# A change to a kernel

A Trainium2 kernel in Tile for eight cores. Each change is traced through the code before it is run; then its result is given, and at the end why.

## The inputs

From the reference program:

~~~python
kernel_name = 'mk_adj_preln_d2_adj_512_86c548'
def setup_float32(seed: int = 0):
    np.random.seed(seed)
    _w = jnp.asarray
    def _rec_inputs():
        import jax
        import jax.numpy as jnp
        _gk = jax.random.key(0)
        x = -0.0003929 + 0.9999 * jax.random.normal(jax.random.fold_in(_gk, 1), (32, 512, 512), jnp.float32)
        _w = (1.0 + jnp.arange(512, dtype=jnp.float32)) ** -0.5
        _w = _w / _w.mean()
        _pij = jnp.clip(0.0078125 * _w[:, None] * _w[None, :], 0.0, 1.0)
        _a = jax.random.uniform(jax.random.fold_in(_gk, 2), (512, 512)) < _pij
        _a = jnp.logical_or(_a, jnp.eye(512, dtype=bool))
        _af = _a.astype(jnp.float32)
        _af = _af * jax.random.uniform(jax.random.fold_in(_gk, 3), (512, 512), jnp.float32, 0.05, 1)
        adj = _af
        return x, adj
    x, adj = _rec_inputs()
    def _L0_gnn_setup():
        import jax, jax.numpy as jnp
        import numpy as np
        B, N, D, O = (8, 4096, 512, 512)
        key = jax.random.key(0)
        k1, k2, k3, k4 = jax.random.split(key, 4)
        x = jax.random.normal(k1, (B, N, D), dtype=jnp.float32)
        adj = jax.random.uniform(k2, (N, N), dtype=jnp.float32)
        weight = jax.random.normal(k3, (D, O), dtype=jnp.float32) * 0.02
        bias = jax.random.normal(k4, (O,), dtype=jnp.float32) * 0.02
        return {'x': x, 'adj': adj, 'weight': weight, 'bias': bias}
    _L0_gnn_all = _L0_gnn_setup()
    _L0_gnn_in = {k: v for k, v in _L0_gnn_all.items() if k in ('weight', 'bias', )}
    del _L0_gnn_all
    def _L1_gnn_setup():
        import jax, jax.numpy as jnp
        import numpy as np
        B, N, D, H = (4, 2048, 512, 8)
        HD = D // H
        key = jax.random.key(0)
        ks = jax.random.split(key, 10)
        x = jax.random.normal(ks[0], (B, N, D), dtype=jnp.float32)
        adj = (jax.random.uniform(ks[1], (N, N)) < 0.1).astype(jnp.float32)
        s = 1.0 / np.sqrt(D)
        Wq = jax.random.normal(ks[2], (D, D), dtype=jnp.float32) * s
        Wk = jax.random.normal(ks[3], (D, D), dtype=jnp.float32) * s
        Wv = jax.random.normal(ks[4], (D, D), dtype=jnp.float32) * s
        Wo = jax.random.normal(ks[5], (D, D), dtype=jnp.float32) * s
        bq = jnp.zeros((D,), jnp.float32)
        bk = jnp.zeros((D,), jnp.float32)
        bv = jnp.zeros((D,), jnp.float32)
        bo = jnp.zeros((D,), jnp.float32)
        return {'x': x, 'adj': adj, 'Wq': Wq, 'bq': bq, 'Wk': Wk, 'bk': bk, 'Wv': Wv, 'bv': bv, 'Wo': Wo, 'bo': bo}
    _L1_gnn_all = _L1_gnn_setup()
    _L1_gnn_in = {k: v for k, v in _L1_gnn_all.items() if k in ('Wq', 'bq', 'Wk', 'bk', 'Wv', 'bv', 'Wo', 'bo', )}
    del _L1_gnn_all
    return {
        "x": x,
        "adj": adj,
        "L0_gnn_weight": _L0_gnn_in["weight"],
        "L0_gnn_bias": _L0_gnn_in["bias"],
        "L1_gnn_Wq": _L1_gnn_in["Wq"],
        "L1_gnn_bq": _L1_gnn_in["bq"],
        "L1_gnn_Wk": _L1_gnn_in["Wk"],
        "L1_gnn_bk": _L1_gnn_in["bk"],
        "L1_gnn_Wv": _L1_gnn_in["Wv"],
        "L1_gnn_bv": _L1_gnn_in["bv"],
        "L1_gnn_Wo": _L1_gnn_in["Wo"],
        "L1_gnn_bo": _L1_gnn_in["bo"],
    }
def setup_inputs():
    return {k: jnp.asarray(v).astype(jnp.bfloat16) for k, v in setup_float32(0).items()}
~~~

## The kernel

This version passes the check below.

~~~python
from concourse import mybir
from concourse.masks import make_identity
from concourse.libnrt import PhysicalAddress, get_dma_mask_from_physical, logical_to_physical_core_id
FP32 = mybir.dt.float32
BF16 = mybir.dt.bfloat16
ACT = mybir.ActivationFunctionType
ALU = mybir.AluOpType
AX = mybir.AxisListType
P = 128
T = 4
N = 512
H = 8
HD = 64
NB = 4
EPS = 1e-5
def input_shard_spec():
    return {"x": (("core_a", "core_b", "hbm"), None, None)}
def kernel(tc, ins, outs):
    from contextlib import ExitStack
    nc = tc.nc
    x, adj, out = ins["x"], ins["adj"], outs[0]
    with ExitStack() as stack:
        pool = lambda name, bufs, **k: stack.enter_context(tc.tile_pool(name=name, bufs=bufs, **k))
        const = pool("const", 1)
        one = pool("one", 1)
        work = pool("work", 2)
        small = pool("small", 3)
        ppool = pool("pp", 12)
        xpool = pool("xx", 3)
        psS = stack.enter_context(tc.psum_pool(name="psS", bufs=2))
        psM = stack.enter_context(tc.psum_pool(name="psM", bufs=3))
        psO = stack.enter_context(tc.psum_pool(name="psO", bufs=1))
        xs = [const.tile([P, T, N], BF16, name=f"xt{b}") for b in range(NB)]
        x_v = [x[b, :, :].rearrange("(t p) d -> p t d", p=P) for b in range(NB)]
        adj_n = const.tile([P, T, N], BF16, name="adj_n")
        adj_v = adj[:, :].rearrange("(t p) m -> p t m", p=P)
        W = {}
        def load_w(k, eng):
            w = const.tile([P, T, N], BF16, name="w_" + k)
            eng.dma_start(out=w[:], in_=ins[k][:, :].rearrange("(t p) o -> p t o", p=P))
            W[k] = w
        x_tile = lambda t, eng: eng.dma_start(out=xs[0][:, t, :], in_=x_v[0][:, t, :])
        x_tile(0, nc.sync)
        x_tile(2, nc.scalar)
        x_tile(1, nc.sync)
        x_tile(3, nc.scalar)
        nc.sync.dma_start(out=adj_n[:, 0:2, :], in_=adj_v[:, 0:2, :])
        nc.scalar.dma_start(out=adj_n[:, 2:4, :], in_=adj_v[:, 2:4, :])
        b0 = const.tile([P, N], BF16, name="b0")
        load_w("L0_gnn_weight", nc.sync)
        nc.scalar.dma_start(out=b0[:], in_=ins["L0_gnn_bias"][:].partition_broadcast(P))
        load_w("L1_gnn_Wq", nc.sync)
        load_w("L1_gnn_Wk", nc.sync)
        load_w("L1_gnn_Wv", nc.sync)
        nc.sync.dma_start(out=xs[1][:], in_=x_v[1])
        load_w("L1_gnn_Wo", nc.sync)
        bo = const.tile([P, N], BF16, name="bo")
        nc.sync.dma_start(out=bo[:], in_=ins["L1_gnn_bo"][:].partition_broadcast(P))
        nc.sync.dma_start(out=xs[2][:], in_=x_v[2])
        nc.sync.dma_start(out=xs[3][:], in_=x_v[3])
        pid = nc.sync.partition_id()
        ident = const.tile([P, P], BF16, name="ident")
        make_identity(nc, ident[:])
        halves = const.tile([P, T], FP32, name="halves")
        nc.gpsimd.memset(halves[:], -0.5)
        bcol = const.tile([P, 3, T], BF16, name="bcol")
        for i, k in enumerate(("L1_gnn_bq", "L1_gnn_bk", "L1_gnn_bv")):
            nc.gpsimd.dma_start(out=bcol[:, i, :], in_=ins[k][:].rearrange("(t p) -> p t", p=P))
        bcf = const.tile([P, 3, T], FP32, name="bcf")
        zeros = const.tile([P, N], BF16, name="zeros")
        nc.vector.memset(zeros[:], 0.0)
        ones = const.tile([1, P], BF16, name="ones")
        nc.vector.memset(ones[:], 1.0)
        now = [0.0]
        pend = []
        seq = [0]
        def at(dt, fn):
            seq[0] += 1
            pend.append((now[0] + dt, seq[0], fn))
        def adv(dt):
            end = now[0] + dt
            while True:
                due = [e for e in pend if e[0] <= end]
                if not due:
                    break
                e = min(due, key=lambda e: e[:2])
                pend.remove(e)
                now[0] = max(now[0], e[0])
                e[2]()
            now[0] = end
        done = set()
        def need(*keys):
            for k in keys:
                while k not in done:
                    adv(0.1)
        def flush():
            while pend:
                adv(1.0)
        adjT = const.tile([P, T, N], BF16, name="adjT")
        ET = const.tile([P, T, N], BF16, name="ET")
        bo2 = const.tile([P, N], FP32, name="bo2")
        vaug = []
        for i in range(2):
            v = const.tile([P, T, H, HD + 1], BF16, name=f"vaug{i}")
            nc.gpsimd.memset(v[:, :, :, HD : HD + 1], 1.0)
            vaug.append(v)
        def transpose4(dst, src, evac):
            ps = psM.tile([P, T, P], BF16, name="mm")
            for c in range(T):
                nc.tensor.transpose(ps[:, c, :], src[:, c * P : (c + 1) * P], ident[:])
            adv(0.3)
            evac(dst, ps[:])
        def group(lhs, rhs, evac, i):
            ps = psM.tile([P, N], FP32, name="mm")
            for c in range(T):
                nc.tensor.matmul(ps[:], lhs(c, i), rhs(c), start=c == 0, stop=c == T - 1)
            adv(1.06)
            evac(i, ps)
        e_n = one.tile([P, T, N], BF16, name="e_n")
        m_n = xpool.tile([P, T, N], FP32, name="x2")
        nmxs = {}
        def mask_rows(t):
            amax = small.tile([P, 1], FP32, name="amax")
            nc.vector.tensor_reduce(out=amax[:], in_=adj_n[:, t, :], axis=AX.X, op=ALU.max)
            nc.vector.tensor_scalar(m_n[:, t, :], adj_n[:, t, :], -1.0, 1e9, ALU.add, ALU.mult)
            nmxs[t] = small.tile([P, 1], FP32, name="nmx", bufs=4)
            nc.vector.tensor_scalar(nmxs[t][:], amax[:], -1.0, -1e9, ALU.add, ALU.mult)
        def mask_exp(t):
            nc.scalar.activation(e_n[:, t, :], m_n[:, t, :], ACT.Exp, bias=nmxs[t][:])
        def mask_T(t):
            transpose4(ET[:, :, t * P : (t + 1) * P], e_n[:, t, :], nc.vector.tensor_copy)
        def make_bo2():
            bvb = const.tile([P, T, P], BF16, name="bvb")
            nc.vector.tensor_copy(bvb[:], bcol[:, 2, :].unsqueeze(2).to_broadcast([P, T, P]))
            group(
                lambda c, i: bvb[:, c, :],
                lambda c: W["L1_gnn_Wo"][:, c, :],
                lambda i, ps: nc.vector.tensor_tensor(bo2[:], ps[:], bo[:], ALU.add),
                0,
            )
        def ln_tile(src):
            st = small.tile([P, 6], FP32, name="st", bufs=8)
            mv = small.tile([P, 2], FP32, name="mv", bufs=8)
            nc.vector.bn_stats(st[:], src)
            nc.vector.bn_aggr(mv[:], st[:])
            ve = small.tile([P, 1], FP32, name="ve", bufs=8)
            nc.vector.tensor_scalar(ve[:], mv[:, 1:2], EPS, None, ALU.add)
            rs = small.tile([P, 1], FP32, name="rs", bufs=8)
            nc.gpsimd.tensor_tensor(rs[:], ve[:], halves[:, 0:1], ALU.pow)
            return mv, rs
        hs, xbs, yTs, hns, hTs, qs, ks, ys, oTs = ({} for _ in range(9))
        def tile_of(d, b, name, pool=None):
            if b not in d:
                d[b] = (pool or one).tile([P, T, N], BF16, name=name)
            return d[b]
        def ln1(b, t):
            xt = xs[b]
            h = tile_of(hs, b, "h", work)
            mv, rs = ln_tile(xt[:, t, :])
            nm = small.tile([P, 1], FP32, name="nm", bufs=8)
            def mid():
                nc.vector.scalar_tensor_tensor(nm[:], mv[:, 0:1], -1.0, rs[:], ALU.mult, ALU.mult)
            def fin():
                nc.scalar.activation(h[:, t, :], xt[:, t, :], ACT.Relu, scale=rs[:], bias=nm[:])
                done.add(("h", b, t))
            at(2.0, mid)
            at(3.4, fin)
        def add_b0(b, t):
            if t == 0:
                xbs[b] = xpool.tile([P, T, N], FP32, name="x2")
            nc.gpsimd.tensor_tensor(xbs[b][:, t, :], xs[b][:, t, :], b0[:], ALU.add)
        def add_bo2(b, t):
            nc.gpsimd.tensor_tensor(xbs[b][:, t, :], xbs[b][:, t, :], bo2[:], ALU.add)
        def yT_(b, i):
            yT = tile_of(yTs, b, "yT")
            need(*(("h", b, t) for t in range(T)))
            h = hs[b]
            group(lambda c, i: h[:, c, i * P : (i + 1) * P], lambda c: adjT[:, c, :], lambda i, ps: nc.scalar.copy(yT[:, i, :], ps[:]), i)
        def L0_(b, i):
            hn = tile_of(hns, b, "hn")
            xb, yT = xbs[b], yTs[b]
            def evac(i, ps):
                nc.vector.tensor_tensor(xb[:, i, :], ps[:], xb[:, i, :], ALU.add)
                mv, rs = ln_tile(xb[:, i, :])
                def fin():
                    nc.vector.tensor_scalar(hn[:, i, :], xb[:, i, :], mv[:, 0:1], rs[:], ALU.subtract, ALU.mult)
                    done.add(("hn", b, i))
                at(2.4, fin)
            group(lambda c, i: yT[:, c, i * P : (i + 1) * P], lambda c: W["L0_gnn_weight"][:, c, :], evac, i)
        def hT_(b, t):
            need(("hn", b, t))
            hT = tile_of(hTs, b, "hT")
            transpose4(hT[:, :, t * P : (t + 1) * P], hns[b][:, t, :], lambda d, s: nc.scalar.activation(d, s, ACT.Relu))
        def qk_(b, i, j, on_dve):
            z = tile_of((qs, ks)[j], b, "qT" if j == 0 else "kT", work)
            w = W["L1_gnn_Wq" if j == 0 else "L1_gnn_Wk"]
            hT = hTs[b]
            def evac(i, ps):
                if on_dve:
                    nc.vector.tensor_scalar(z[:, i, :], ps[:], bcf[:, j, i : i + 1], None, ALU.add)
                else:
                    nc.scalar.activation(z[:, i, :], ps[:], ACT.Identity, bias=bcf[:, j, i : i + 1])
            group(lambda c, i: w[:, c, i * P : (i + 1) * P], lambda c: hT[:, c, :], evac, i)
        def q_(b, i):
            qk_(b, i, 0, False)
        def k_(b, i):
            qk_(b, i, 1, False)
        def v_(b, i):
            v, hT = vaug[b % 2], hTs[b]
            group(
                lambda c, i: hT[:, c, i * P : (i + 1) * P],
                lambda c: W["L1_gnn_Wv"][:, c, :],
                lambda i, ps: nc.vector.tensor_copy(v[:, i, :, 0:HD], ps[:].rearrange("p (h d) -> p h d", h=H)),
                i,
            )
        def scores(b, s):
            hp, kt2 = s // 2, s % 2
            qT, kT = qs[b], ks[b]
            tiles = []
            for kt in (2 * kt2, 2 * kt2 + 1):
                ps = psS.tile([P, 2, N], FP32, name="S")
                for i in range(2):
                    sl = slice(i * HD, (i + 1) * HD)
                    nc.tensor.matmul(ps[:, i, :], kT[sl, hp, kt * P : (kt + 1) * P], qT[sl, hp, :], start=True, stop=True, tile_position=(i * HD, 0))
                tiles.append((kt, ps))
            adv(0.65)
            for n, (kt, ps) in enumerate(tiles):
                pe = work.tile([P, 2, N], BF16, name="pe", bufs=3)
                nc.scalar.activation(pe[:], ps[:], ACT.Exp, scale=0.125)
                pt = ppool.tile([P, 2, N], BF16, name="pt")
                pts.setdefault((b, hp), []).append(pt)
                def mult(pe=pe, pt=pt, kt=kt):
                    nc.vector.tensor_tensor(pt[:], pe[:], ET[:, kt, :].unsqueeze(1).to_broadcast([P, 2, N]), ALU.mult)
                    done.add(("p", b, hp, kt))
                at(1.2 + 0.95 * n, mult)
        def av(b, hd):
            need(*(("p", b, hd // 2, kt) for kt in range(T)))
            v, on, pt = vaug[b % 2], ons[b], pts[b, hd // 2]
            po = psO.tile([P, T, HD + 1], FP32, name="O")
            for qt in range(T):
                for kt in range(T):
                    nc.tensor.matmul(po[:, qt, :], pt[kt][:, hd % 2, qt * P : (qt + 1) * P], v[:, kt, hd, :], start=kt == 0, stop=kt == T - 1)
            adv(0.7)
            ri = small.tile([P, T, 1], FP32, name="ri")
            nc.vector.reciprocal(ri[:], po[:, :, HD : HD + 1])
            nc.vector.tensor_tensor(on[:, :, hd, :], po[:, :, 0:HD], ri[:].to_broadcast([P, T, HD]), ALU.mult)
        def av_half(b, hp, qh):
            need(*(("p", b, hp, kt, qh) for kt in range(T)))
            v, on, pt = vaug[b % 2], ons[b], pts[b, hp, qh]
            po = psO.tile([P, 2, 2, HD + 1], FP32, name="O")
            for i in range(2):
                for j in range(2):
                    for kt in range(T):
                        nc.tensor.matmul(
                            po[:, i, j, :], pt[kt // 2][:, i, kt % 2, j * P : (j + 1) * P], v[:, kt, 2 * hp + i, :], start=kt == 0, stop=kt == T - 1
                        )
            adv(0.7)
            ri = small.tile([P, 2, 2, 1], FP32, name="ri")
            nc.vector.reciprocal(ri[:], po[:, :, :, HD : HD + 1])
            nc.vector.tensor_tensor(
                on[:, 2 * qh : 2 * qh + 2, 2 * hp : 2 * hp + 2, :].rearrange("p q h d -> p h q d"),
                po[:, :, :, 0:HD],
                ri[:].to_broadcast([P, 2, 2, HD]),
                ALU.mult,
            )
        def scores_half(b, hp, qh):
            qT, kT = qs[b], ks[b]
            sets = []
            Q = N // 2
            for kt2 in range(2):
                ps = psS.tile([P, 2, 2, Q], FP32, name="S")
                for j in range(2):
                    kt = 2 * kt2 + j
                    for i in range(2):
                        sl = slice(i * HD, (i + 1) * HD)
                        nc.tensor.matmul(ps[:, i, j, :], kT[sl, hp, kt * P : (kt + 1) * P], qT[sl, hp, qh * Q : (qh + 1) * Q], start=True, stop=True, tile_position=(i * HD, 0))
                sets.append((kt2, ps))
            adv(0.65)
            for n, (kt2, ps) in enumerate(sets):
                pe = work.tile([P, 2, 2, Q], BF16, name="pe", bufs=3)
                nc.scalar.activation(pe[:], ps[:], ACT.Exp, scale=0.125)
                pt = ppool.tile([P, 2, 2, Q], BF16, name="pt")
                pts.setdefault((b, hp, qh), []).append(pt)
                def mult(pe=pe, pt=pt, kt2=kt2):
                    nc.vector.tensor_tensor(
                        pt[:], pe[:], ET[:, 2 * kt2 : 2 * kt2 + 2, qh * Q : (qh + 1) * Q].unsqueeze(1).to_broadcast([P, 2, 2, Q]), ALU.mult
                    )
                    for kt in (2 * kt2, 2 * kt2 + 1):
                        done.add(("p", b, hp, kt, qh))
                at(1.2 + 0.95 * n, mult)
        def oT_(b, t):
            oT = tile_of(oTs, b, "oT")
            transpose4(oT[:, :, t * P : (t + 1) * P], ons[b][:, t, :, :].rearrange("p h d -> p (h d)"), nc.scalar.copy)
        def Wo_(b, i):
            y = tile_of(ys, b, "y", work)
            oT, xb = oTs[b], xbs[b]
            group(
                lambda c, i: oT[:, c, i * P : (i + 1) * P],
                lambda c: W["L1_gnn_Wo"][:, c, :],
                lambda i, ps: nc.vector.tensor_tensor(y[:, i, :], ps[:], xb[:, i, :], ALU.add),
                i,
            )
        pieces = [(b, t, t + 2) for b in range(NB - 1) for t in (0, 2)] + [(NB - 1, t, t + 1) for t in range(T)]
        every = {(b, t0): nc.dram_tensor(f"every{b}_{t0}", [8, t1 - t0, P, N], BF16) for b, t0, t1 in pieces}
        phys_of = [[logical_to_physical_core_id(r, k, trn_type="TRN2") for r in range(128)] for k in range(2)]
        def send(b, t0, t1):
            y = ys[b]
            dst = every[b, t0]
            sem = cc.sems[pieces.index((b, t0, t1))]
            for arm in tc.SwitchCoreId([E.Pool], n=256):
                rank = arm.logical % 8
                target = phys_of[arm.node_id_4 & 1][arm.logical - rank]
                mask = get_dma_mask_from_physical(arm.pa.phys, target)
                if rank:
                    pa = PhysicalAddress.from_phys(target)
                    cc.remote_dma(
                        dst[rank, :, :, :].rearrange("t p d -> p t d"),
                        y[:, t0:t1, :],
                        remote_sem=sem,
                        pid=pa.pnc,
                        routing_id=pa.rid,
                        dma_engine_mask=mask,
                    )
                else:
                    cc.wait_entry_barrier(synchronizes=[])
                    total = 0
                    for k in range(1, 8):
                        total += bin(get_dma_mask_from_physical(phys_of[arm.node_id_4 & 1][arm.logical + k], target)).count("1")
                    cc.wait_inc(sem, total, acquire=[dst[:, :, :, :]])
            outv = out[:, :, :].rearrange("(r b) (t p) d -> b r t p d", b=NB, p=P)[b]
            nc.sync.dma_start(out=outv[0, t0:t1, :, :].rearrange("t p d -> p t d"), in_=y[:, t0:t1, :], cond=pid == 0)
            return dst, outv
        def store(b, t0, t1, sent):
            dst, outv = sent
            n = t1 - t0
            nc.sync.dma_start(
                out=outv[1:8, t0:t1, :, :].rearrange("r t p d -> r (t p d)"),
                in_=dst[1:8, :, :, :].rearrange("r t p d -> r (t p d)"),
                cond=pid == 0,
            )
        E = mybir.EngineType
        ons, pts = {}, {}
        n_ = lambda f, *idx: [(f, 1, i) for i in idx]
        b_ = lambda f, *idx: [(f, 0, i) for i in idx]
        p_ = lambda f, *idx: [(f, -1, i) for i in idx]
        cc = stack.enter_context(
            tc.collective(replica_groups=[list(range(8))], shared_outs=[e[:, :, :, :] for e in every.values()], sems=len(pieces))
        )
        def ship(b, t0, t1):
            sent = send(b, t0, t1)
            store(b, t0, t1, sent)
        def S_(b, i):
            scores(b, i)
        def av_(b, hd):
            av(b, hd)
        def ln1_(b, i):
            ln1(b, i)
        def x0_(b, i):
            add_b0(b, i)
        def x2_(b, i):
            add_bo2(b, i)
        def ship_(b, i):
            at(0.8, lambda: ship(b, i, i + 2))
        def bo2_(b, i):
            if b == 0:
                make_bo2()
        def window(b, plan):
            for f, d, i in plan:
                if 0 <= b + d < NB:
                    f(b + d, i)
        PLAN = (
            p_(av_, 6) + b_(v_, 0) + b_(S_, 0) + n_(x0_, 0) + b_(v_, 1, 2) + p_(av_, 7) + b_(v_, 3)
            + b_(S_, 1) + b_(bo2_, 0) + n_(x0_, 1) + b_(q_, 1) + p_(oT_, 0, 1) + b_(x2_, 0, 1) + b_(k_, 1) + p_(oT_, 2, 3)
            + b_(S_, 2) + n_(x0_, 2) + b_(av_, 0) + p_(Wo_, 0, 1) + p_(ship_, 0) + b_(q_, 2) + b_(x2_, 2, 3)
            + b_(S_, 3) + n_(x0_, 3) + b_(av_, 1) + b_(k_, 2) + n_(yT_, 0, 1)
            + b_(S_, 4) + [(ln1_, 2, 0)] + b_(av_, 2) + n_(yT_, 2, 3) + b_(q_, 3)
            + b_(S_, 5) + [(ln1_, 2, 1)] + b_(av_, 3) + b_(k_, 3) + n_(L0_, 0, 1)
            + b_(S_, 6) + [(ln1_, 2, 2)] + b_(av_, 4) + n_(L0_, 2, 3)
            + b_(S_, 7) + [(ln1_, 2, 3)] + b_(av_, 5) + n_(hT_, 0, 1) + p_(Wo_, 2) + n_(hT_, 2, 3) + p_(Wo_, 3) + p_(ship_, 2)
            + n_(q_, 0) + n_(k_, 0)
        )
        FIRST = [(ln1_, 1, i) for i in range(T)]
        def hS(b, i):
            scores_half(b, i % T, i // T)
        def avA(b, hp):
            av_half(b, hp, 0)
        def avB(b, hp):
            av_half(b, hp, 1)
        def tail_(b, i):
            at(0.8, lambda: ship(b, i, i + 1))
        LAST = (
            p_(av_, 6) + b_(v_, 0) + b_(hS, 0) + b_(x2_, 0, 1) + b_(q_, 1) + p_(av_, 7) + b_(k_, 1)
            + b_(v_, 1) + b_(hS, 1) + b_(x2_, 2, 3) + b_(v_, 2) + p_(oT_, 0, 1) + b_(v_, 3) + p_(oT_, 2, 3) + p_(Wo_, 0)
            + b_(avA, 0) + p_(Wo_, 1) + p_(ship_, 0) + b_(q_, 2) + b_(k_, 2)
            + p_(Wo_, 2) + b_(hS, 2) + b_(avA, 1) + p_(Wo_, 3) + p_(ship_, 2) + b_(q_, 3) + b_(k_, 3)
            + b_(hS, 3) + b_(avA, 2) + b_(hS, 4) + b_(avA, 3) + b_(hS, 5) + b_(oT_, 0, 1) + b_(avB, 0)
            + b_(Wo_, 0) + b_(tail_, 0) + b_(hS, 6) + b_(Wo_, 1) + b_(tail_, 1) + b_(avB, 1)
            + b_(hS, 7) + b_(avB, 2, 3) + b_(oT_, 2, 3)
            + b_(Wo_, 2) + b_(tail_, 2) + b_(Wo_, 3) + b_(tail_, 3)
        )
        def dummy(n):
            ps = psM.tile([P, N], FP32, name="mm")
            for _ in range(n):
                nc.tensor.matmul(ps[:], zeros[:, 0:P], zeros[:], start=True, stop=True)
        def startup():
            h = tile_of(hs, 0, "h", work)
            yT = tile_of(yTs, 0, "yT")
            hn = tile_of(hns, 0, "hn")
            x2 = xbs[0] = xpool.tile([P, T, N], FP32, name="x2")
            def chain(src, relu):
                st = [small.tile([P, 6], FP32, name="st", bufs=8) for _ in range(T)]
                mv = [small.tile([P, 2], FP32, name="mv", bufs=8) for _ in range(T)]
                ve = [small.tile([P, 1], FP32, name="ve", bufs=8) for _ in range(T)]
                rs = [small.tile([P, 1], FP32, name="rs", bufs=8) for _ in range(T)]
                nm = [small.tile([P, 1], FP32, name="nm", bufs=8) for _ in range(T)]
                for t in range(T + 2):
                    if t < T:
                        nc.vector.bn_stats(st[t][:], src(t))
                        nc.vector.bn_aggr(mv[t][:], st[t][:])
                        nc.vector.tensor_scalar(ve[t][:], mv[t][:, 1:2], EPS, None, ALU.add)
                        nc.gpsimd.tensor_tensor(rs[t][:], ve[t][:], halves[:, 0:1], ALU.pow)
                    u = t - 1
                    if 0 <= u < T:
                        nc.vector.scalar_tensor_tensor(nm[u][:], mv[u][:, 0:1], -1.0, rs[u][:], ALU.mult, ALU.mult)
                        relu(u, rs[u][:], nm[u][:])
            dummy(12)
            for t in range(T):
                ps = psM.tile([P, T, P], BF16, name="mm")
                for c in range(T):
                    nc.tensor.transpose(ps[:, c, :], adj_n[:, t, c * P : (c + 1) * P], ident[:])
                if t < 2:
                    nc.scalar.copy(adjT[:, :, t * P : (t + 1) * P], ps[:])
                else:
                    at(0, lambda t=t, ps=ps: nc.vector.tensor_copy(adjT[:, :, t * P : (t + 1) * P], ps[:]))
            chain(
                lambda t: xs[0][:, t, :],
                lambda t, rs, nm: nc.scalar.activation(h[:, t, :], xs[0][:, t, :], ACT.Relu, scale=rs, bias=nm),
            )
            adv(0)
            for t in range(T):
                mask_rows(t)
            pss = [psS.tile([P, 2, N], FP32, name="S") for _ in range(2)]
            for c in range(T):
                for i in range(T):
                    nc.tensor.matmul(pss[i // 2][:, i % 2, :], h[:, c, i * P : (i + 1) * P], adjT[:, c, :], start=c == 0, stop=c == T - 1)
            for i in range(T):
                (nc.vector.tensor_copy if i % 2 else nc.scalar.copy)(yT[:, i, :], pss[i // 2][:, i % 2, :])
            for t in range(T):
                mask_exp(t)
            l0 = [psM.tile([P, N], FP32, name="mm") for _ in range(2)]
            l0s = psS.tile([P, 2, N], FP32, name="S")
            l0 = [l0[0][:], l0[1][:], l0s[:, 0, :], l0s[:, 1, :]]
            for i in range(T):
                nc.tensor.matmul(l0[i], ident[:], xs[0][:, i, :], start=True, stop=False)
                nc.tensor.matmul(l0[i], ones[:], b0[0:1, :], start=False, stop=False)
                for c in range(T):
                    nc.tensor.matmul(l0[i], yT[:, c, i * P : (i + 1) * P], W["L0_gnn_weight"][:, c, :], start=False, stop=c == T - 1)
            chain(
                lambda t: l0[t],
                lambda t, rs, nm: nc.scalar.activation(hn[:, t, :], l0[t], ACT.Relu, scale=rs, bias=nm),
            )
            for t in range(T):
                done.add(("hn", 0, t))
            nc.vector.tensor_copy(bcf[:], bcol[:])
            for t in range(T):
                mask_T(t)
                nc.vector.tensor_copy(x2[:, t, :], l0[t])
                hT_(0, t)
            q_(0, 0)
            k_(0, 0)
        with tc.manual_schedule(engines={E.PE, E.DVE, E.Activation, E.Pool}):
            startup()
            for b in range(NB):
                ons[b] = work.tile([P, T, H, HD], BF16, name="on")
                if b == 0:
                    plan = list(PLAN)
                    marks = [k for k, e in enumerate(plan) if e[0] is S_][:T]
                    for t, k in reversed(list(enumerate(marks))):
                        plan.insert(k + 1, FIRST[t])
                    window(b, plan)
                else:
                    window(b, PLAN if b < NB - 1 else LAST)
            flush()
~~~

## The check

Each version is built for the chip and then run in the instruction-level simulator with its race detector on. The run must end, and the outputs must be finite and agree with the reference within bounds. A version can fail by a data race, a semaphore race, a deadlock, NaN or inf, wrong values, a read of memory that it has not written, or a refusal by the build. The simulator fills memory that was never written with NaN and refuses most reads of bytes that still belong to an earlier tile. Tile gives a tile its slot at its first write; tiles of one tag take their slots in the order in which the code first writes them, while other ready work may be reordered; a deadlock over slots is found when the kernel is built. The race detector takes semaphore waits and drains, with what follows from them, as order. Queue order serves between TensorE's matmuls and transposes, except in the row-tile case below; on another engine it does not order a compute instruction's write after an earlier compute instruction's read, whatever the distance. It also counts as data races, when nothing orders them, two engines on one PSUM bank and 32-partition quadrant, reads included; two matmuls from different row tiles of one tiling mode into one bank and quadrant; and two Pool instructions in which different Q7 cores both read or both write the same 16 partitions, the cores being counted from each operand's start partition. A wait on an engine's compute instruction covers its earlier compute instructions. Most reads of SBUF or PSUM bytes last written under another tensor's name are refused, padding included.

## Change 1, to the kernel above

~~~diff
--- before.py
+++ after.py
@@ -129,24 +129,25 @@
             nc.scalar.activation(e_n[:, t, :], m_n[:, t, :], ACT.Exp, bias=nmxs[t][:])
         def mask_T(t):
             transpose4(ET[:, :, t * P : (t + 1) * P], e_n[:, t, :], nc.vector.tensor_copy)
+        bvb = const.tile([P, T, P], BF16, name="bvb")
         def make_bo2():
-            bvb = const.tile([P, T, P], BF16, name="bvb")
-            nc.vector.tensor_copy(bvb[:], bcol[:, 2, :].unsqueeze(2).to_broadcast([P, T, P]))
             group(
                 lambda c, i: bvb[:, c, :],
                 lambda c: W["L1_gnn_Wo"][:, c, :],
                 lambda i, ps: nc.vector.tensor_tensor(bo2[:], ps[:], bo[:], ALU.add),
                 0,
             )
-        def ln_tile(src):
-            st = small.tile([P, 6], FP32, name="st", bufs=8)
-            mv = small.tile([P, 2], FP32, name="mv", bufs=8)
-            nc.vector.bn_stats(st[:], src)
-            nc.vector.bn_aggr(mv[:], st[:])
-            ve = small.tile([P, 1], FP32, name="ve", bufs=8)
-            nc.vector.tensor_scalar(ve[:], mv[:, 1:2], EPS, None, ALU.add)
-            rs = small.tile([P, 1], FP32, name="rs", bufs=8)
-            nc.gpsimd.tensor_tensor(rs[:], ve[:], halves[:, 0:1], ALU.pow)
+        def ln_pair(srcs):
+            st = small.tile([P, 2, 6], FP32, name="st2", bufs=4)
+            mv = small.tile([P, 2, 2], FP32, name="mv2", bufs=4)
+            ve = small.tile([P, 2], FP32, name="ve2", bufs=4)
+            rs = small.tile([P, 2], FP32, name="rs2", bufs=4)
+            for j in range(2):
+                nc.vector.bn_stats(st[:, j, :], srcs[j])
+            for j in range(2):
+                nc.vector.bn_aggr(mv[:, j, :], st[:, j, :])
+            nc.vector.tensor_scalar(ve[:], mv[:, :, 1], EPS, None, ALU.add)
+            nc.gpsimd.tensor_tensor(rs[:], ve[:], halves[:, 0:2], ALU.pow)
             return mv, rs
         hs, xbs, yTs, hns, hTs, qs, ks, ys, oTs = ({} for _ in range(9))
         def tile_of(d, b, name, pool=None):
@@ -156,15 +157,16 @@
         def ln1(b, t):
             xt = xs[b]
             h = tile_of(hs, b, "h", work)
-            mv, rs = ln_tile(xt[:, t, :])
-            nm = small.tile([P, 1], FP32, name="nm", bufs=8)
+            mv, rs = ln_pair([xt[:, t + j, :] for j in range(2)])
+            nm = small.tile([P, 2], FP32, name="nm2", bufs=4)
             def mid():
-                nc.vector.scalar_tensor_tensor(nm[:], mv[:, 0:1], -1.0, rs[:], ALU.mult, ALU.mult)
-            def fin():
-                nc.scalar.activation(h[:, t, :], xt[:, t, :], ACT.Relu, scale=rs[:], bias=nm[:])
-                done.add(("h", b, t))
-            at(2.0, mid)
-            at(3.4, fin)
+                nc.vector.scalar_tensor_tensor(nm[:], mv[:, :, 0], -1.0, rs[:], ALU.mult, ALU.mult)
+            def fin(j):
+                nc.scalar.activation(h[:, t + j, :], xt[:, t + j, :], ACT.Relu, scale=rs[:, j : j + 1], bias=nm[:, j : j + 1])
+                done.add(("h", b, t + j))
+            at(3.0, mid)
+            at(4.5, lambda: fin(0))
+            at(6.0, lambda: fin(1))
         def add_b0(b, t):
             if t == 0:
                 xbs[b] = xpool.tile([P, T, N], FP32, name="x2")
@@ -181,11 +183,14 @@
             xb, yT = xbs[b], yTs[b]
             def evac(i, ps):
                 nc.vector.tensor_tensor(xb[:, i, :], ps[:], xb[:, i, :], ALU.add)
-                mv, rs = ln_tile(xb[:, i, :])
-                def fin():
-                    nc.vector.tensor_scalar(hn[:, i, :], xb[:, i, :], mv[:, 0:1], rs[:], ALU.subtract, ALU.mult)
-                    done.add(("hn", b, i))
-                at(2.4, fin)
+                if i % 2 == 0:
+                    return
+                mv, rs = ln_pair([xb[:, i - 1, :], xb[:, i, :]])
+                def fin(j):
+                    nc.vector.tensor_scalar(hn[:, i - 1 + j, :], xb[:, i - 1 + j, :], mv[:, j, 0:1], rs[:, j : j + 1], ALU.subtract, ALU.mult)
+                    done.add(("hn", b, i - 1 + j))
+                at(2.6, lambda: fin(0))
+                at(2.7, lambda: fin(1))
             group(lambda c, i: yT[:, c, i * P : (i + 1) * P], lambda c: W["L0_gnn_weight"][:, c, :], evac, i)
         def hT_(b, t):
             need(("hn", b, t))
@@ -370,16 +375,15 @@
                     f(b + d, i)
         PLAN = (
             p_(av_, 6) + b_(v_, 0) + b_(S_, 0) + n_(x0_, 0) + b_(v_, 1, 2) + p_(av_, 7) + b_(v_, 3)
-            + b_(S_, 1) + b_(bo2_, 0) + n_(x0_, 1) + b_(q_, 1) + p_(oT_, 0, 1) + b_(x2_, 0, 1) + b_(k_, 1) + p_(oT_, 2, 3)
+            + b_(S_, 1) + [(ln1_, 2, 0)] + n_(x0_, 1) + b_(q_, 1, ) + b_(k_, 1) + p_(oT_, 0, 1) + b_(x2_, 0, 1) + b_(bo2_, 0) + p_(oT_, 2, 3)
             + b_(S_, 2) + n_(x0_, 2) + b_(av_, 0) + p_(Wo_, 0, 1) + p_(ship_, 0) + b_(q_, 2) + b_(x2_, 2, 3)
-            + b_(S_, 3) + n_(x0_, 3) + b_(av_, 1) + b_(k_, 2) + n_(yT_, 0, 1)
-            + b_(S_, 4) + [(ln1_, 2, 0)] + b_(av_, 2) + n_(yT_, 2, 3) + b_(q_, 3)
-            + b_(S_, 5) + [(ln1_, 2, 1)] + b_(av_, 3) + b_(k_, 3) + n_(L0_, 0, 1)
-            + b_(S_, 6) + [(ln1_, 2, 2)] + b_(av_, 4) + n_(L0_, 2, 3)
-            + b_(S_, 7) + [(ln1_, 2, 3)] + b_(av_, 5) + n_(hT_, 0, 1) + p_(Wo_, 2) + n_(hT_, 2, 3) + p_(Wo_, 3) + p_(ship_, 2)
+            + b_(S_, 3) + [(ln1_, 2, 2)] + n_(x0_, 3) + b_(av_, 1) + b_(k_, 2) + n_(yT_, 0, 1)
+            + b_(S_, 4) + b_(av_, 2) + n_(yT_, 2, 3) + b_(q_, 3)
+            + b_(S_, 5) + b_(av_, 3) + n_(L0_, 0) + b_(k_, 3) + n_(L0_, 1)
+            + b_(S_, 6) + n_(L0_, 2) + b_(av_, 4) + n_(L0_, 3) + n_(hT_, 0, 1)
+            + b_(S_, 7) + b_(av_, 5) + p_(Wo_, 2, 3) + n_(hT_, 2, 3) + p_(ship_, 2)
             + n_(q_, 0) + n_(k_, 0)
         )
-        FIRST = [(ln1_, 1, i) for i in range(T)]
         def hS(b, i):
             scores_half(b, i % T, i // T)
         def avA(b, hp):
@@ -389,10 +393,10 @@
         def tail_(b, i):
             at(0.8, lambda: ship(b, i, i + 1))
         LAST = (
-            p_(av_, 6) + b_(v_, 0) + b_(hS, 0) + b_(x2_, 0, 1) + b_(q_, 1) + p_(av_, 7) + b_(k_, 1)
-            + b_(v_, 1) + b_(hS, 1) + b_(x2_, 2, 3) + b_(v_, 2) + p_(oT_, 0, 1) + b_(v_, 3) + p_(oT_, 2, 3) + p_(Wo_, 0)
-            + b_(avA, 0) + p_(Wo_, 1) + p_(ship_, 0) + b_(q_, 2) + b_(k_, 2)
-            + p_(Wo_, 2) + b_(hS, 2) + b_(avA, 1) + p_(Wo_, 3) + p_(ship_, 2) + b_(q_, 3) + b_(k_, 3)
+            p_(av_, 6) + b_(v_, 0) + b_(hS, 0) + b_(x2_, 0, 1) + p_(av_, 7) + b_(q_, 1) + p_(oT_, 0, 1) + b_(k_, 1) + p_(oT_, 2, 3)
+            + b_(hS, 1) + b_(x2_, 2, 3) + p_(Wo_, 0, 1) + p_(ship_, 0) + b_(v_, 1) + p_(Wo_, 2, 3) + p_(ship_, 2) + b_(v_, 2, 3)
+            + b_(avA, 0) + b_(q_, 2) + b_(k_, 2) + b_(avA, 1)
+            + b_(hS, 2) + b_(q_, 3) + b_(k_, 3)
             + b_(hS, 3) + b_(avA, 2) + b_(hS, 4) + b_(avA, 3) + b_(hS, 5) + b_(oT_, 0, 1) + b_(avB, 0)
             + b_(Wo_, 0) + b_(tail_, 0) + b_(hS, 6) + b_(Wo_, 1) + b_(tail_, 1) + b_(avB, 1)
             + b_(hS, 7) + b_(avB, 2, 3) + b_(oT_, 2, 3)
@@ -462,22 +466,18 @@
             for t in range(T):
                 done.add(("hn", 0, t))
             nc.vector.tensor_copy(bcf[:], bcol[:])
+            nc.vector.tensor_copy(bvb[:], bcol[:, 2, :].unsqueeze(2).to_broadcast([P, T, P]))
             for t in range(T):
                 mask_T(t)
                 nc.vector.tensor_copy(x2[:, t, :], l0[t])
                 hT_(0, t)
+                if t % 2 == 0:
+                    ln1(1, t)
             q_(0, 0)
             k_(0, 0)
         with tc.manual_schedule(engines={E.PE, E.DVE, E.Activation, E.Pool}):
             startup()
             for b in range(NB):
                 ons[b] = work.tile([P, T, H, HD], BF16, name="on")
-                if b == 0:
-                    plan = list(PLAN)
-                    marks = [k for k, e in enumerate(plan) if e[0] is S_][:T]
-                    for t, k in reversed(list(enumerate(marks))):
-                        plan.insert(k + 1, FIRST[t])
-                    window(b, plan)
-                else:
-                    window(b, PLAN if b < NB - 1 else LAST)
+                window(b, PLAN if b < NB - 1 else LAST)
             flush()
~~~

### Trace

1. Hunks in order.
   - `bvb` moves out of `make_bo2` to setup. Its filling copy moves to `startup`.
   - `ln_tile` becomes `ln_pair`, with tags `st2`, `mv2`, `ve2`, `rs2` (bufs 4, two rows at once).
   - `ln1` covers rows t and t+1, with tag `nm2` and delays 3.0, 4.5 and 6.0.
   - `L0_` normalises only at odd i, for rows i-1 and i.
   - `PLAN` is reordered: `ln1_` at offsets 0 and 2, with `bo2_`, `k_`, `L0_`, `hT_` and `Wo_` moved. `FIRST` goes away.
   - `LAST` is reordered.
   - `startup` gains the `bvb` copy and `ln1(1, 0)`, `ln1(1, 2)`. The window loop loses its insertion of `FIRST`.

2. `bvb`. Who writes it before `lambda c, i: bvb[:, c, :]` reads it? `nc.vector.tensor_copy(bvb[:], bcol[:, 2, :].unsqueeze(2).to_broadcast([P, T, P]))` now runs in `startup`, right after the `bcf` copy of the same `bcol`. `bcol` is filled by three gpsimd DMAs issued during setup. `make_bo2` runs in window 0, later. The size is 128·4·2 = 1024 bytes per partition in the same `const` pool as before. This closes.

3. `ln_pair` shapes. `mv[:, :, 1]` is [P, 2] with step 2, `ve` is [P, 2], and `halves[:, 0:2]` is [P, 2] out of the [P, 4] memset to -0.5. The Pool pow has all operands at partition 0, so each Q7 core keeps to its own 16 partitions. Pool touches only SBUF. In `scalar_tensor_tensor(nm[:], mv[:, :, 0], -1.0, rs[:], ...)` all tensors are [P, 2] in SBUF and start in the same quadrant, so the two-quadrant hazard of VectorE does not arise. The scalars `rs[:, j : j + 1]` and `mv[:, j, 0:1]` are [P, 1]. All are legal.

4. Does `bn_aggr` of j=0 run straight after its `bn_stats`? The sequence is stats 0, stats 1, aggr 0, aggr 1. The Trainium skill says that VectorE's automatic DRAIN after every op does not make a same-engine read-after-write safe, and the race detector takes semaphore waits and drains as order, so a wait or an explicit drain is needed. The tiles here are tracked by Tile, which generates the semaphores, and `manual_schedule` is only given an engine set. The printed lines show no critical section, so the wait stands.

5. Rotation of the four-buffer tags. In `startup` `ln1(1,0)` and `ln1(1,2)` take two sets. Window 0 adds `ln1(2,0)` at S 1, `ln1(2,2)` at S 3, then the pairs of L0 rows (0,1) and (2,3). Is a fifth set first written while the first is still to be read? The readers of the first set are deferred at most 6.0 after `startup`, and many `adv` calls pass before the L0 pairs: each `group` advances 1.06. `nm2` is first written in `mid`, in the order the calls come. No cycle appears.

6. `h` tiles come from `work`, bufs 2: hs[0], hs[1], then hs[2] in the slot of hs[0]. hs[0] is read only by the startup matmuls, emitted before window 0. hs[3] in window 1 takes the slot of hs[1], whose reads are `n_(yT_, ...)` in window 0. For b=2, `b + d` = 4 fails `0 <= b + d < NB`, so `ln1_` is skipped. Batch 1 gets h from `startup`: t=0 covers rows 0,1 and t=2 covers rows 2,3, so `need(("h", 1, t))` is met after advancing.

7. `L0_` in the new order: L0 0, k 3, L0 1, S 6, L0 2, av 4, L0 3, hT 0,1. The `hn` keys 0 and 1 come from L0 1, keys 2 and 3 from L0 3. `hT_` calls `need`, which advances 0.1 at a time until the fin runs at 2.6 or 2.7. At every call of hT all four keys are pending or done, so this is not an endless Python loop. `L0_` reads `xbs[b]`, whose rows are added by `x0_` 0 to 3 after S 0 to S 3. This closes.

8. Now the moved `bo2_`. The old line was `b_(S_, 1) + b_(bo2_, 0) + n_(x0_, 1) + b_(q_, 1) + p_(oT_, 0, 1) + b_(x2_, 0, 1)`. The new one is `... + b_(k_, 1) + p_(oT_, 0, 1) + b_(x2_, 0, 1) + b_(bo2_, 0) + p_(oT_, 2, 3)`. Does anything write `bo2` before `x2_` reads it in window 0?
   - Writers: only `nc.vector.tensor_tensor(bo2[:], ps[:], bo[:], ALU.add)` in `make_bo2`, called only from `bo2_` when b == 0. `startup` fills `bvb` but never calls `make_bo2`.
   - Window 0 by hand: the `p_` entries have b + d = -1 and are skipped. The sequence is S(0,1), ln1(2,0), x0(1,1), q(0,1), k(0,1), x2(0,0), x2(0,1), then bo2(0,0).
   - `x2_` calls `add_bo2` at once, not through `at`: `nc.gpsimd.tensor_tensor(xbs[b][:, t, :], xbs[b][:, t, :], bo2[:], ALU.add)`. So Pool reads all 2048 bytes per partition of `bo2` twice, for rows 0 and 1, before any instruction that writes it exists in program order.

9. Could scheduling put the write first? Dependencies are tracked by access history as instructions are traced. The later write of `bo2` becomes a write after those reads, so it has to wait for them. `bo2` is a fresh `const` tile (bufs 1) with its own name, and its slot comes only at the first write, which is later. Neither a `memset` nor a DMA touches it. The read is therefore of never-written bytes on every schedule. If it were let through, the NaN fill would enter rows 0 and 1 of `xbs[0]`, and `Wo_` would carry it to the output for batch 0.

10. Remaining places.
   - `LAST`: hS 1 needs q 1 and k 1, which precede it; hS 2 and hS 3 follow q 2, k 2, q 3 and k 3. `v_` 1 to 3 precede avA 0. Previous-batch oT 0 to 3 follow av 7, and Wo follows oT.
   - `p_(ship_, 0)` and `p_(ship_, 2)` follow the matching Wo pairs in both plans. The semaphore list `pieces` is untouched.
   - `pt`, bufs 12: LAST holds the two halves hS 0 and hS 1 before avA 0, with two tiles each. There is room.
   - `x2` rotation: m_n, batch 0, 1, 2, 3 over three slots. The slot of batch 0 is taken in window 2 and its last read is Wo(0,3) in window 1.

11. Weighing. The paired layer norm, the moved `bvb` and the other reorderings close. The one fault is certain on every schedule: `add_bo2(0, 0)` reads `bo2` ahead of its only writer. The forecast is a refused read of unwritten memory. A NaN report would be a later form of the same fault, and a builder's refusal is possible because the tile has no slot yet.

Verdict before the run: it reads memory that it has not written, or goes out of bounds (chance of passing: 3 in 100).

### Result

The version read memory that it had not written, or went out of bounds.

~~~text
concourse.bass_interp.WorkerFailure: Worker process crashed during simulation: 1 (exit code 1), 2 (exit code 1), 3 (exit code 1), 4 (exit code 1), 5 (exit code 1), 6 (exit code 1), 7 (exit code 1), 8 (exit code 1)
Worker 1 raised RuntimeError: Attempt to read data for sbuf tensor bo2_169 (id: 26) accessed memory that's uninitialized
(The other workers' errors are in this exception's `raised`, and on stderr.)
~~~

## Trying a fix

Steps 8 and 9 found it: the message's SBUF tensor `bo2_169` is the `bo2` that `add_bo2` reads in window 0 before `make_bo2` writes it. A repair can place `b_(bo2_, 0)` ahead of `b_(x2_, 0, 1)`; swapping those two entries keeps the rest of the reordering.

~~~diff
--- before.py
+++ after.py
@@ -376,5 +376,5 @@
         PLAN = (
             p_(av_, 6) + b_(v_, 0) + b_(S_, 0) + n_(x0_, 0) + b_(v_, 1, 2) + p_(av_, 7) + b_(v_, 3)
-            + b_(S_, 1) + [(ln1_, 2, 0)] + n_(x0_, 1) + b_(q_, 1, ) + b_(k_, 1) + p_(oT_, 0, 1) + b_(x2_, 0, 1) + b_(bo2_, 0) + p_(oT_, 2, 3)
+            + b_(S_, 1) + [(ln1_, 2, 0)] + n_(x0_, 1) + b_(q_, 1, ) + b_(k_, 1) + p_(oT_, 0, 1) + b_(bo2_, 0) + b_(x2_, 0, 1) + p_(oT_, 2, 3)
             + b_(S_, 2) + n_(x0_, 2) + b_(av_, 0) + p_(Wo_, 0, 1) + p_(ship_, 0) + b_(q_, 2) + b_(x2_, 2, 3)
             + b_(S_, 3) + [(ln1_, 2, 2)] + n_(x0_, 3) + b_(av_, 1) + b_(k_, 2) + n_(yT_, 0, 1)
~~~

`make_bo2` writes all of `bo2` before the first `add_bo2`, so Pool gains a tracked read after write. Its `mm` tile is still released by its own evacuation, and no space is added. The remaining risk is a fault hidden behind the refused read, in the paired tags with four buffers or in `LAST`. By count each reused slot has its last reader emitted first, so a pass is likely. Chance of passing: 90 in 100.

The patched version passed the check.

The passing run confirms that swapping `b_(bo2_, 0)` with `b_(x2_, 0, 1)` cures the fault; the patched version was not run on a chip. The paired layer norm and the other reorderings stay. In window 0 the first two bias additions now follow the `bo2_` group; moving `b_(x2_, 0, 1)` to any later place in `PLAN` behind `b_(bo2_, 0)` would also mend it, because the `Wo_` calls that read these rows come only in the next window. The reorderings in `LAST` were not tested alone.

## Why change 1 failed

The deciding rule comes from the check: a version can fail by a read of memory that it has not written, and here Pool's read of `bo2` is refused as one. Tile takes dependencies from the order in which the code traces accesses, so a writer traced later cannot supply an earlier read. Before the change, `PLAN` placed `b_(bo2_, 0)` directly after `b_(S_, 1)`, ahead of every `x2_` entry.

A chip would be harmed too (not run): Pool would add whatever those bytes held to rows 0 and 1 of `xbs[0]`. `Wo_` adds these to `y`, so row tiles 0 and 1 of each core's batch 0 go out with a wrong bias.

The trace in hindsight. Steps 8 and 9 decided it, and they hold. One sentence of step 10 is too wide: in the new `LAST`, `b_(hS, 2)` comes before `b_(q_, 3) + b_(k_, 3)`. It needs only q 2 and k 2, which do precede it, so that place still closes. The doubt in step 11, "a builder's refusal is possible", is settled: the build went through and the simulator refused the read. The NaN report it held open did not come first. The patched version keeps the rest of the change and passes, so the outcome "This closes" for the other places is borne out in the check. Step 4 leaned on Tile's generated waits, which are not printed. Step 9's claim about the slot rests on the stated Tile rule, not on a printed line.

To carry over. When entries of a hand-ordered schedule are moved, find for each tile that a moved entry reads or writes (here `bo2`) its first writer, and step through the first window to confirm that the writer's call still precedes the first reader's.
